# A change to a kernel

A Trainium2 kernel in raw Bass. Each change is traced through the code before it is run; then its result is given, and at the end why.

## The inputs

From the reference program:

~~~python
kernel_name = 'mk_gnn_preln_d4_gnn_r32_900d8f'
~~~

The reference program's inputs, by name, type and shape:

~~~text
x: float32 [256, 512]
src: int32 [4352]
dst: int32 [4352]
edge_weight: float32 [4352]
L0_gnn_W: float32 [512, 512]
L0_gnn_b: float32 [512]
L0_gnn_diffusion_weights: float32 [4]
L1_gnn_Ws: float32 [8, 512, 64]
L1_gnn_Wb: float32 [8, 64]
L1_gnn_a_w: float32 [8, 128]
L1_gnn_a_b: float32 [8]
L2_gnn_W_l: float32 [512, 512]
L2_gnn_b_l: float32 [512]
L2_gnn_W_r: float32 [512, 512]
L2_gnn_gamma: float32 [512]
L2_gnn_beta: float32 [512]
L3_gnn_weight: float32 [512, 512]
~~~

## The kernel

This version passes the check below. Parts that the changes do not touch are left out, as marked.

~~~python
from contextlib import ExitStack
import concourse.bass as bass
from concourse import mybir
ALU = mybir.AluOpType
ACT = mybir.ActivationFunctionType
F32 = mybir.dt.float32
BF16 = mybir.dt.bfloat16
F32R = mybir.dt.float32r
I32 = mybir.dt.int32
P = 128
EPS = 1e-5
SLOPE = 0.2
STEEP = 4.0
NO_EDGE = -1e30
FLOOR = -1e29
TINY = 1e-30
def gnn_program(nc: bass.Bass, x, edges, edge_w, w0, ws, wl_T, wr_T, w3_T, rows, cols, out):
    N, D = x.shape
    E = edge_w.shape[0] * edge_w.shape[1]
    H, DP = 8, 64
    NT = N // P
    KT = D // P
    ET = E // P
    PAIRS = ET // 2
    CHUNKS = [(0, 1), (1, 4), (4, 9), (9, 14), (14, PAIRS)]
    HP = H // 2
    HALF = H // 2
    ZB = 4
    PIECES = [(0, 0, D, 6), (1, 0, D // 2, 7), (1, D // 2, D, 0)]
    CGB = 0
    with ExitStack() as ctx:
        def sb(name, shape, dt=F32):
            return ctx.enter_context(nc.sbuf_tensor(name, shape, dt))
        sems = {}
        def sem(name):
            sems[name] = ctx.enter_context(nc.semaphore(name))
            return sems[name]
# ... lines 38 to 54 left out
        wr_s = ws_s
        w_part = [sb(f"w_{part}", [P, KT, D], F32R) for part in ("high", "low")]
        xT_part = [sb(f"xT_{part}", [P, KT, N], F32R) for part in ("high", "low")]
        THREE = ((0, 0), (0, 1), (1, 0))
        rows_s = sb("rows_s", [P, rows.shape[1]])
# ... lines 60 to 63 left out
        ab_b = rows_s[:, 2 * D + 4:2 * D + 4 + H]
        beta_b = rows_s[:, 2 * D + 4 + H:3 * D + 4 + H]
        a_b = rows_s[:, 3 * D + 4 + H:5 * D + 4 + H].rearrange("p (j n) -> p j n", j=2)
        ident = sb("ident", [P, P])
        eye = sb("eye", [P, NT, N])
        probs = sb("probs", [P, H, NT, N])
        eye_w = {i: probs[:, i - 1] for i in (1, 2)}
        eps_s = sb("eps_s", [P, 1])
        warm = sb("warm", [P, 1])
        prod = [sb("prod", [P, KT, D])[:, :, :], probs[:, 4:8].rearrange("p h t n -> p h (t n)")]
        prod_b = [hs[1][:, j, :] for j in range(2)]
        v_s = sb("v_s", [P, KT + 1, 2, H])
        v_part = [sb(f"v_{part}", [P, KT, 2 * H], F32R) for part in ("high", "low")]
        ident_r = sb("ident_r", [16, 16], F32R)
        wx = sb("wx", [P, NT, H, DP])
        cnt = sb("cnt", [P, NT, N])
        cnt_T = sb("cnt_T", [P, NT, N])
        sym = probs[:, 2]
        poly = [probs[:, 3], wx[:].rearrange("p t h d -> p (t h d)")[:, 0:NT * N].rearrange("p (t n) -> p t n", t=NT), probs[:, 3]]
        cnt_mean = eye
        mask = sb("mask", [P, NT, N])
        weighted_T = cnt_T
        rsum = sb("rsum", [P, NT])
        dinv = sb("dinv", [P, NT])
        dinv_w3 = sb("dinv_w3", [P, NT])
        rsum_w0 = sb("rsum_w0", [P, NT])
        deg = sb("deg", [P, NT])
        deg1 = sb("deg1", [P, NT])
        rdeg = sb("rdeg", [P, NT])
        sum0 = sb("sum0", [P, NT])
        nmean0 = sb("nmean0", [P, NT])
        sq0 = sb("sq0", [P, NT])
        bst = sb("bst", [P, 4, NT, 6])
        bmv = sb("bmv", [P, 4, NT, 2])
        sd = sb("sd", [P, 4, NT])
        rs = sb("rs", [P, 4, NT])
        nmr = sb("nmr", [P, 4, NT])
        hwb = agg2T[:].rearrange("p (t j) n -> p t (j n)", t=NT)
        tu = sb("tu", [P, NT, 2, H])
        tuT = [sb(f"tuT_{part}", [16, N], F32R) for part in ("high", "low")]
        zmax = sb("zmax", [P, NT, H])
        top = sb("top", [P, NT, H])
        smax = sb("smax", [P, NT, H])
        shift = sb("shift", [P, NT, H])
        t4 = sb("t4", [P, NT, H])
        z_s, term = ([buf[:, i].rearrange("p (t n) -> p t n", t=NT) for i in range(ZB)] for buf in (prod[0], w0_s))
        den = sb("den", [P, NT, H])
        rden = sb("rden", [P, NT, H])
        r_s = probs[:, 0:2].rearrange("p h t n -> p (h t) n")
        y_s = probs[:, 2:4].rearrange("p h t n -> p (h t) n")
        bn6 = sb("bn6", [P, KT, 6])
        bn2 = sb("bn2", [P, KT, 2])
        bn_sd = sb("bn_sd", [P, KT])
        bn_rs = sb("bn_rs", [P, KT])
        bn_sc = sb("bn_sc", [P, KT])
        bank = [ctx.enter_context(nc.psum_tensor(f"bank{i}", [P, 512], F32)) for i in range(8)]
        def halves(b):
            return bank[b][:, :].rearrange("p (a n) -> p a n", a=2)
        MIX = 4
        BY_DVE = (3, 5, 7)
        TB = (3, 6, 7)
        for name in ("ld_edges", "ld_ew", "ld_x0", "ld_x1", "ld_w0", "ld_ws", "ld_wl", "ld_wr",
                     "ld_w3", "ld_rows", "ld_cols", "node_ids", "ident_ok", "eye_ok", "eye_w_ok", "x2_beta", "identr_ok", "prod_ok", "zero_ok",
                     "edges_ok", "ew_ok", "hot_ok", "srcw0_ok", "counted", "srcw1_ok", "srcw2_ok",
                     "counts_pe", "cnt_dve", "cnt_act", "cntT_pe", "cntT_ok", "sym_ok", "dinv_ok", "rsum_ok", "y2s_ok",
                     "poly0_ok", "prod1_pe", "poly1_ok", "prod2_pe", "poly2_ok",
                     "mask_ok", "rdeg_ok", "rdegb_pe", "cntmean_ok",
                     "h0T_pe", "h0T_act", "h0T_act2", "hw_pe", "hwb_ok", "mix_pe", "mixrelu_ok", "sum0_ok", "nmean0_ok", "sq0_ok", "rs0_ok",
                     "v_ok", "vb_ok", "h1T_pe", "h1T_hi", "h1T_lo", "ws_hi", "ws_lo", "wr_hi", "wr_lo", "w3_hi", "w3_lo", "l2r_pe", "v_hi", "v_lo", "tu_pe", "tu_ok", "tuT_pe", "tuT_ok", "tuT_lo",
                     "ub_pe", "zmax_ok", "top_ok", "smax_ok", "shift_ok", "wx_pe", "wx_ok",
                     "relu4_ok", "t4_ok", "leaky_ok", "exp_ok", "term_ok", "termT_pe", "probs_act", "probs_dve", "att_pe", "scaled_ok", "x2_ok",
                     "h2T_pe", "h2T_hi", "h2T_lo", "agg2_pe", "agg2_act", "agg2_dve", "l2_pe", "relu_ok", "bn_ok", "bnsd_ok",
                     "bnaff_ok", "y_ok", "yT_pe", "weighed_pe", "wT_ok",
                     "agg3_pe", "agg3_hi", "agg3_lo", "l3_pe", "x_ok", "warm_ok", "stored", "dve_own", "act_own", "pool_own"):
            sem(name)
        for layer in range(4):
            for name in ("mv", "sd", "nmr", "h_act", "h_dve"):
                sem(f"ln{layer}_{name}")
        S = sems
        block = ctx.enter_context(nc.Block())
        @block.sync
        def _(sp):
# ... lines 146 to 149 left out
            sp.dma_start(w0_s[:], w0.rearrange("(k p) n -> p k n", p=P)).then_inc(S["ld_w0"], 16)
            sp.dma_start(rows_s[:], rows.broadcast_to([P, rows.shape[1]])).then_inc(S["ld_rows"], 16)
            sp.dma_start(cols_s[:], cols).then_inc(S["ld_cols"], 16)
            for dst, src, name in ((ws_s, ws, "ld_ws"), (wl_s, wl_T, "ld_wl"), (w3_s, w3_T, "ld_w3"), (wr_s, wr_T, "ld_wr")):
                if name == "ld_wr":
                    sp.wait_ge(S["ws_lo"], 1)
                sp.dma_start(dst[:], src.rearrange("(k p) n -> p k n", p=P)).then_inc(S[name], 16)
            for i, (t, a, b, _) in enumerate(PIECES):
# ... lines 158 to 161 left out
        def _(pool):
            nc.gpsimd.memset(eps_s[:], EPS).then_inc(S["zero_ok"], 1)
            nc.gpsimd.iota(node_id[:], pattern=[[1, N], [0, 2]], base=0, channel_multiplier=0,
                           allow_small_or_imprecise_dtypes=True).then_inc(S["node_ids"], 1)
            nc.gpsimd.memset(ident[:], 0.0).then_inc(S["pool_own"], 1)
            nc.gpsimd.memset(eye[:], 0.0).then_inc(S["pool_own"], 1)
            pool.wait_ge(S["pool_own"], 2)
            pool.wait_ge(S["ld_ew"], 16)
            nc.gpsimd.tensor_copy(ew_part[:, 0, :], ew[:]).then_inc(S["ew_ok"], 1)
            pool.wait_ge(S["ew_ok"], 1)
            nc.gpsimd.tensor_tensor(ew_rest[:, 0, :], ew[:], ew_part[:, 0, :], ALU.subtract).then_inc(S["pool_own"], 1)
            pool.wait_ge(S["pool_own"], 3)
            nc.gpsimd.tensor_copy(ew_part[:, 1, :], ew_rest[:, 0, :]).then_inc(S["ew_ok"], 1)
            pool.wait_ge(S["ew_ok"], 2)
            nc.gpsimd.tensor_tensor(ew_lo32[:], ew_rest[:, 0, :], ew_part[:, 1, :], ALU.subtract).then_inc(S["ew_ok"], 1)
            pool.wait_ge(S["ew_ok"], 3)
            nc.gpsimd.affine_select(out=ident[:], in_=ident[:], compare_op=ALU.not_equal, fill=1.0, base=0,
# ... lines 179 to 183 left out
            def middle_part(c):
                a, b = CHUNKS[c]
                pool.wait_ge(S["hot_ok"], 2 * c + 2)
                nc.gpsimd.tensor_tensor(
                    src_w[1][:, a:b], src_hot[:, a:b],
                    ew_part[:, 1, 2 * a:2 * b].rearrange("p (g i) -> p g i", i=2).unsqueeze(2).broadcast_to([P, b - a, N, 2]),
                    ALU.mult).then_inc(S["srcw1_ok"], 1)
                pool.wait_ge(S["srcw1_ok"], c + 1)
            def score_products(j):
                nc.gpsimd.tensor_tensor(prod[j], ws_s[:], a_b[:, j].unsqueeze(1).broadcast_to([P, KT, D]), ALU.mult
                                        ).then_inc(S["prod_ok"], 1)
                pool.wait_ge(S["prod_ok"], 2 * j + 1)
                nc.gpsimd.tensor_tensor(prod_b[j], wb_b, a_b[:, j], ALU.mult).then_inc(S["prod_ok"], 1)
                pool.wait_ge(S["prod_ok"], 2 * j + 2)
            for c in range(3):
# ... lines 199 to 203 left out
            def low_weights(raw, high_ok, low_ok):
                pool.wait_ge(S[high_ok], 1)
                nc.gpsimd.tensor_tensor(w_part[1][:], raw[:], w_part[0][:].bitcast(F32), ALU.subtract).then_inc(S[low_ok], 1)
                pool.wait_ge(S[low_ok], 1)
            low_weights(ws_s, "ws_hi", "ws_lo")
            middle_part(3)
            middle_part(4)
            for h in range(H):
                pool.wait_ge(S["relu4_ok"], h + 1)
                nc.gpsimd.tensor_tensor(term[h % ZB], term[h % ZB], z_s[h % ZB], ALU.add).then_inc(S["leaky_ok"], 1)
                pool.wait_ge(S["leaky_ok"], h + 1)
            low_weights(wr_s, "wr_hi", "wr_lo")
            for t, name in enumerate(("ln2_h_act", "ln2_h_dve")):
                pool.wait_ge(S[name], 1)
                if t:
                    pool.wait_ge(S["x2_beta"], t)
                nc.gpsimd.tensor_tensor(xs[2][:, t, :], xs[2][:, t, :], beta_b, ALU.add).then_inc(S["x2_beta"], 1)
            low_weights(w3_s, "w3_hi", "w3_lo")
        @block.scalar
        def _(act):
            def layernorm_act(layer):
                act.wait_ge(S[f"ln{layer}_mv"], NT)
                nc.scalar.activation(sd[:, layer, :], bmv[:, layer, :, 1], ACT.Sqrt, bias=eps_s[:, 0:1]).then_inc(S[f"ln{layer}_sd"], 1)
                act.wait_ge(S[f"ln{layer}_nmr"], 1)
                nc.scalar.activation(hs[layer][:, 0, :], xs[layer][:, 0, :], ACT.Relu, bias=nmr[:, layer, 0:1],
                                     scale=rs[:, layer, 0:1]).then_inc(S[f"ln{layer}_h_act"], 1)
            def weight_low(c):
                a, b = CHUNKS[c]
                act.wait_ge(S["hot_ok"], 2 * c + 2)
                for g in range(a, b):
                    for i in range(2):
                        last = nc.scalar.activation(src_w[2][:, g, :, i], src_hot[:, g, :, i], ACT.Copy,
                                                    scale=ew_lo32[:, 2 * g + i:2 * g + i + 1])
                last.then_inc(S["srcw2_ok"], 1)
# ... lines 238 to 257 left out
            for j in range(2):
                act.wait_ge(S["h0T_pe"], j + 1)
                nc.scalar.copy(h0T[:, 2 * j:2 * j + 2, :], halves(4 + j)).then_inc(S["h0T_act"], 1)
            act.wait_ge(S["counts_pe"], 2)
            nc.scalar.copy(cnt[:, 1, :], bank[1][:, 0:N]).then_inc(S["cnt_act"], 1)
            act.wait_ge(S["ld_rows"], 16)
            act.wait_ge(S["eye_ok"], 1)
# ... lines 265 to 268 left out
            act.wait_ge(S["ld_ws"], 16)
            nc.scalar.copy(w_part[0][:], ws_s[:]).then_inc(S["ws_hi"], 1)
            weight_low(4)
            act.wait_ge(S["dinv_ok"], 1)
            for t in range(NT):
                act.wait_ge(S["mix_pe"], t + 1)
                nc.scalar.activation(xs[1][:, t, :], bank[MIX + t][:], ACT.Relu, scale=dinv[:, t:t + 1]).then_inc(S["mixrelu_ok"], 1)
            layernorm_act(1)
            for j in range(2):
                act.wait_ge(S["h1T_pe"], j + 1)
                nc.scalar.copy(xT_part[0][:, 2 * j:2 * j + 2, :], halves(4 + j)).then_inc(S["h1T_hi"], 1)
            nc.scalar.activation(warm[:], eps_s[:], ACT.Exp).then_inc(S["warm_ok"], 1)
            act.wait_ge(S["tuT_pe"], 1)
            nc.scalar.copy(tuT[0][:], bank[3][0:16, 0:N]).then_inc(S["tuT_ok"], 1)
            def steep_side(h):
                act.wait_ge(S["zmax_ok"], NT * h + NT)
                if h >= ZB:
                    act.wait_ge(S["termT_pe"], h - ZB + 1)
                for dt in range(NT):
                    last = nc.scalar.activation(term[h % ZB][:, dt, :], z_s[h % ZB][:, dt, :], ACT.Relu, bias=t4[:, dt, h:h + 1],
                                                scale=STEEP)
                last.then_inc(S["relu4_ok"], 1)
            def exponentials(h):
                act.wait_ge(S["leaky_ok"], h + 1)
                act.wait_ge(S["shift_ok"], h // 2 + 1)
                for dt in range(NT):
                    last = nc.scalar.activation(term[h % ZB][:, dt, :], term[h % ZB][:, dt, :], ACT.Exp, bias=shift[:, dt, h:h + 1],
                                                scale=SLOPE)
                last.then_inc(S["exp_ok"], 1)
            def sources_first(h):
                act.wait_ge(S["termT_pe"], h + 1)
                nc.scalar.copy(probs[:, h], halves(TB[h % len(TB)])).then_inc(S["probs_act"], 1)
            act.wait_ge(S["t4_ok"], 1)
            steep_side(0)
# ... lines 303 to 311 left out
            act.wait_ge(S["wx_pe"], NT)
            nc.scalar.copy(w_part[0][:], wr_s[:]).then_inc(S["wr_hi"], 1)
            layernorm_act(2)
            for j in range(2):
                act.wait_ge(S["h2T_pe"], j + 1)
                nc.scalar.copy(xT_part[0][:, 2 * j:2 * j + 2, :], halves(4 + j)).then_inc(S["h2T_hi"], 1)
            act.wait_ge(S["agg2_pe"], 1)
            nc.scalar.copy(agg2T[:, 0:2, :], halves(0)).then_inc(S["agg2_act"], 1)
            act.wait_ge(S["ld_w3"], 16)
            act.wait_ge(S["l2r_pe"], 1)
            nc.scalar.copy(w_part[0][:], w3_s[:]).then_inc(S["w3_hi"], 1)
            for m in range(KT):
                act.wait_ge(S["l2_pe"], m + 1)
                nc.scalar.activation(r_s[:, m, :], bank[4 + m][:, 0:N], ACT.Relu,
                                     bias=cols_s[:, CGB + m:CGB + m + 1]).then_inc(S["relu_ok"], 1)
                act.wait_ge(S["bn_ok"], m + 1)
                nc.scalar.activation(bn_sd[:, m:m + 1], bn2[:, m, 1:2], ACT.Sqrt, bias=eps_s[:, 0:1]).then_inc(S["bnsd_ok"], 1)
            layernorm_act(3)
            act.wait_ge(S["weighed_pe"], 1)
            nc.scalar.copy(weighted_T[:], halves(2)).then_inc(S["wT_ok"], 1)
            for j in range(2):
                act.wait_ge(S["agg3_pe"], j + 1)
                nc.scalar.copy(xT_part[0][:, 2 * j:2 * j + 2, :], halves(4 + j)).then_inc(S["agg3_hi"], 1)
        @block.vector
        def _(dve):
            own = [0]
            def then(ins):
                own[0] += 1
                ins.then_inc(S["dve_own"], 1)
                dve.wait_ge(S["dve_own"], own[0])
            def layernorm_stats(layer, ready):
                for t in range(NT):
                    ready(t)
                    then(nc.vector.bn_stats(bst[:, layer, t, :], xs[layer][:, t, :]))
                    nc.vector.bn_aggr(bmv[:, layer, t, :], bst[:, layer, t, :]).then_inc(S[f"ln{layer}_mv"], 1)
            def layernorm_apply(layer):
                dve.wait_ge(S[f"ln{layer}_sd"], 1)
                then(nc.vector.reciprocal(rs[:, layer, :], sd[:, layer, :]))
                nc.vector.scalar_tensor_tensor(out=nmr[:, layer, :], in0=bmv[:, layer, :, 0], scalar=-1.0, in1=rs[:, layer, :],
                                               op0=ALU.mult, op1=ALU.mult).then_inc(S[f"ln{layer}_nmr"], 1)
                dve.wait_ge(S[f"ln{layer}_nmr"], 1)
                then(nc.vector.tensor_scalar(hs[layer][:, 1, :], xs[layer][:, 1, :], rs[:, layer, 1:2], nmr[:, layer, 1:2],
                                             ALU.mult, ALU.add))
                nc.vector.tensor_scalar(hs[layer][:, 1, :], hs[layer][:, 1, :], 0.0, None, ALU.max).then_inc(S[f"ln{layer}_h_dve"], 1)
            def one_hot(hot, which, c):
                a, b = CHUNKS[c]
                idx = edges_bf[:, which, 2 * a:2 * b].rearrange("p (g i) -> p g i", i=2)
                nc.vector.tensor_tensor(hot[:, a:b], idx.unsqueeze(2).broadcast_to([P, b - a, N, 2]),
                                        node_id[:].unsqueeze(1).broadcast_to([P, b - a, N, 2]), ALU.is_equal).then_inc(S["hot_ok"], 1)
            def weight_high(c):
                a, b = CHUNKS[c]
                if c + 1 < len(CHUNKS):
                    dve.wait_ge(S["counted"], c + 1)
                else:
                    dve.wait_ge(S["counts_pe"], NT)
                dve.wait_ge(S["srcw1_ok"], c + 1)
                dve.wait_ge(S["srcw2_ok"], c + 1)
                part = ew_part[:, 0, 2 * a:2 * b].rearrange("p (g i) -> p g i", i=2)
                nc.vector.tensor_tensor(src_w[0][:, a:b], src_hot[:, a:b], part.unsqueeze(2).broadcast_to([P, b - a, N, 2]),
                                        ALU.mult).then_inc(S["srcw0_ok"], 1)
            dve.wait_ge(S["ld_edges"], 16)
            then(nc.vector.tensor_copy(edges_bf[:], edges_i[:]))
            dve.wait_ge(S["node_ids"], 1)
            for c in range(len(CHUNKS)):
                one_hot(dst_hot, 1, c)
                one_hot(src_hot, 0, c)
                if c == 2:
                    dve.wait_ge(S["ln0_sd"], 1)
                    then(nc.vector.reciprocal(rs[:, 0, :], sd[:, 0, :]))
                    nc.vector.tensor_tensor(nmr[:, 0, :], nmean0[:], rs[:, 0, :], ALU.mult).then_inc(S["ln0_nmr"], 1)
            dve.wait_ge(S["ew_ok"], 1)
            weight_high(0)
            weight_high(1)
            def score_vectors(j):
                dve.wait_ge(S["prod_ok"], 2 * j + 2)
                nc.vector.tensor_reduce(v_s[:, 0:KT, j, :], prod[j].rearrange("p k (h d) -> p k h d", d=DP),
                                        mybir.AxisListType.X, ALU.add).then_inc(S["v_ok"], 1)
                nc.vector.tensor_reduce(v_s[:, KT, j, :], prod_b[j].rearrange("p (h d) -> p h d", d=DP),
                                        mybir.AxisListType.X, ALU.add).then_inc(S["v_ok"], 1)
            dve.wait_ge(S["counts_pe"], 1)
            nc.vector.tensor_copy(cnt[:, 0, :], bank[0][:, 0:N]).then_inc(S["cnt_dve"], 1)
            dve.wait_ge(S["cntT_pe"], 1)
            dve.wait_ge(S["cnt_dve"], 1)
            dve.wait_ge(S["cnt_act"], 1)
            dve.wait_ge(S["eye_ok"], 1)
            for t in range(NT):
                nc.vector.tensor_tensor(sym[:, t, :], cnt[:, t, :], halves(3)[:, t, :], ALU.add).then_inc(S["cntT_ok"], 1)
            for t in range(NT):
                dve.wait_ge(S["cntT_ok"], t + 1)
                nc.vector.scalar_tensor_tensor(out=sym[:, t, :], in0=sym[:, t, :], scalar=1.0, in1=eye[:, t, :], op0=ALU.min,
                                               op1=ALU.add, accum_out=rsum[:, t:t + 1]).then_inc(S["sym_ok"], 1)
            dve.wait_ge(S["sym_ok"], NT)
            dve.wait_ge(S["ld_rows"], 16)
# ... lines 405 to 410 left out
            for t in range(NT):
                nc.vector.scalar_tensor_tensor(out=poly[0][:, t, :], in0=sym[:, t, :], scalar=dinv_w3[:, t:t + 1], in1=eye_w[2][:, t, :],
                                               op0=ALU.mult, op1=ALU.add).then_inc(S["poly0_ok"], 1)
            nc.vector.tensor_scalar(rsum_w0[:], rsum[:], dw_b[:, 0:1], None, ALU.mult).then_inc(S["y2s_ok"], 1)
            for t in range(NT):
                nc.vector.tensor_scalar(cnt_T[:, t, :], halves(3)[:, t, :], 1.0, 0.0, ALU.mult, ALU.add,
                                        accum_out=deg[:, t:t + 1]).then_inc(S["cntT_ok"], 1)
            dve.wait_ge(S["cntT_ok"], 2 * NT)
            then(nc.vector.tensor_scalar(deg1[:], deg[:], 1.0, None, ALU.max))
            nc.vector.reciprocal(rdeg[:], deg1[:]).then_inc(S["rdeg_ok"], 1)
            dve.wait_ge(S["prod1_pe"], 1)
            dve.wait_ge(S["eye_w_ok"], 2)
            for t in range(NT):
                nc.vector.scalar_tensor_tensor(out=poly[1][:, t, :], in0=halves(4)[:, t, :], scalar=dinv[:, t:t + 1], in1=eye_w[1][:, t, :],
                                               op0=ALU.mult, op1=ALU.add).then_inc(S["poly1_ok"], 1)
            score_vectors(0)
            dve.wait_ge(S["prod2_pe"], 1)
            dve.wait_ge(S["y2s_ok"], 1)
            for t in range(NT):
                nc.vector.scalar_tensor_tensor(out=poly[2][:, t, :], in0=eye[:, t, :], scalar=rsum_w0[:, t:t + 1], in1=halves(5)[:, t, :],
                                               op0=ALU.mult, op1=ALU.add).then_inc(S["poly2_ok"], 1)
            dve.wait_ge(S["hw_pe"], 1)
            nc.vector.tensor_tensor(hwb[:, 0, :], bank[6][:], b0_b, ALU.add).then_inc(S["hwb_ok"], 1)
            dve.wait_ge(S["hw_pe"], 2)
            nc.vector.tensor_tensor(hwb[:, 1, :], bank[7][:], b0_b, ALU.add).then_inc(S["hwb_ok"], 1)
            score_vectors(1)
            dve.wait_ge(S["v_ok"], 4)
            nc.vector.tensor_tensor(v_s[:, KT, 0, :], v_s[:, KT, 0, :], ab_b, ALU.add).then_inc(S["vb_ok"], 1)
            v_f = v_s[:, 0:KT].rearrange("p k j h -> p k (j h)")
            nc.vector.tensor_copy(v_part[0][:], v_f).then_inc(S["v_hi"], 1)
            def residual_0(t):
                dve.wait_ge(S["mixrelu_ok"], t + 1)
                then(nc.vector.tensor_tensor(xs[1][:, t, :], xs[1][:, t, :], xs[0][:, t, :], ALU.add))
            layernorm_stats(1, residual_0)
            dve.wait_ge(S["v_hi"], 1)
            nc.vector.tensor_tensor(v_part[1][:], v_f, v_part[0][:].bitcast(F32), ALU.subtract).then_inc(S["v_lo"], 1)
            layernorm_apply(1)
            weight_high(2)
            for j in range(2):
                dve.wait_ge(S["h1T_hi"], j + 1)
                nc.vector.tensor_tensor(xT_part[1][:, 2 * j:2 * j + 2, :], halves(4 + j), xT_part[0][:, 2 * j:2 * j + 2, :].bitcast(F32),
                                        ALU.subtract).then_inc(S["h1T_lo"], 1)
            weight_high(3)
            dve.wait_ge(S["tu_pe"], 1)
            dve.wait_ge(S["vb_ok"], 1)
            nc.vector.tensor_tensor(tu[:].rearrange("p t j h -> p t (j h)"), bank[3][:, 0:32].rearrange("p (t c) -> p t c", t=NT),
                                    v_s[:, KT].rearrange("p j h -> p (j h)").unsqueeze(1).broadcast_to([P, NT, 2 * H]),
                                    ALU.add).then_inc(S["tu_ok"], 1)
            dve.wait_ge(S["cntT_ok"], 2 * NT)
            nc.vector.tensor_scalar(mask[:], cnt_T[:], 0.0, NO_EDGE, ALU.is_equal, ALU.mult).then_inc(S["mask_ok"], 1)
            dve.wait_ge(S["rdegb_pe"], 1)
            dve.wait_ge(S["eye_w_ok"], 2)
            dve.wait_ge(S["poly2_ok"], NT)
            nc.vector.tensor_tensor(cnt_mean[:], cnt[:], bank[1][:, 0:N].unsqueeze(1).broadcast_to([P, NT, N]), ALU.mult
                                    ).then_inc(S["cntmean_ok"], 1)
            dve.wait_ge(S["ident_ok"], 1)
            nc.vector.tensor_copy(ident_r[:], ident[0:16, 0:16]).then_inc(S["identr_ok"], 1)
            dve.wait_ge(S["tu_ok"], 1)
            nc.vector.tensor_scalar(t4[:], tu[:, :, 0, :], STEEP, None, ALU.mult).then_inc(S["t4_ok"], 1)
            dve.wait_ge(S["tuT_ok"], 1)
            nc.vector.tensor_tensor(tuT[1][:], bank[3][0:16, 0:N], tuT[0][:].bitcast(F32), ALU.subtract).then_inc(S["tuT_lo"], 1)
            def masked_source(h, dt):
                if dt == 0 and h % 2 == 0:
                    dve.wait_ge(S["ub_pe"], h // 2 + 1)
                if dt == 0 and h >= ZB:
                    dve.wait_ge(S["leaky_ok"], h - ZB + 1)
                nc.vector.tensor_tensor_reduce(
                    out=z_s[h % ZB][:, dt, :], in0=halves(4 + h // 2 % 2)[:, h % 2, :], in1=mask[:, dt, :], scale=1.0, scalar=FLOOR,
                    op0=ALU.add, op1=ALU.max, accum_out=zmax[:, dt, h:h + 1]).then_inc(S["zmax_ok"], 1)
            def shifts(g, between=lambda i: None):
                hh = slice(2 * g, 2 * g + 2)
                t_v = tu[:, :, 0, hh]
                dve.wait_ge(S["zmax_ok"], 4 * g + 4)
                nc.vector.tensor_tensor(top[:, :, hh], t_v, zmax[:, :, hh], ALU.add).then_inc(S["top_ok"], 1)
                between(0)
                dve.wait_ge(S["top_ok"], g + 1)
                nc.vector.scalar_tensor_tensor(out=smax[:, :, hh], in0=top[:, :, hh], scalar=SLOPE, in1=top[:, :, hh],
                                               op0=ALU.mult, op1=ALU.max).then_inc(S["smax_ok"], 1)
                between(1)
                dve.wait_ge(S["smax_ok"], g + 1)
                nc.vector.scalar_tensor_tensor(out=shift[:, :, hh], in0=t_v, scalar=SLOPE, in1=smax[:, :, hh],
                                               op0=ALU.mult, op1=ALU.subtract).then_inc(S["shift_ok"], 1)
            def times_counts(h, dt):
                if dt == 0:
                    dve.wait_ge(S["exp_ok"], h + 1)
                nc.vector.tensor_tensor_reduce(
                    out=term[h % ZB][:, dt, :], in0=term[h % ZB][:, dt, :], in1=cnt_T[:, dt, :], scale=1.0, scalar=0.0,
                    op0=ALU.mult, op1=ALU.add, accum_out=den[:, dt, h:h + 1]).then_inc(S["term_ok"], 1)
            def project_1_out(t):
                dve.wait_ge(S["wx_pe"], t + 1)
                nc.vector.tensor_tensor(wx[:, t].rearrange("p h d -> p (h d)"), bank[6 + t][:], wb_b, ALU.add).then_inc(S["wx_ok"], 1)
            def attention_out(half):
                hh = slice(HALF * half, HALF * half + HALF)
# ... lines 504 to 507 left out
                for dt in range(NT):
                    dve.wait_ge(S["att_pe"], NT * half + dt + 1)
                    nc.vector.tensor_tensor(
                        xs[2][:, dt, cols_h].rearrange("p (h d) -> p h d", d=DP), bank[dt][:, cols_h].rearrange("p (h d) -> p h d", d=DP),
                        rden[:, dt, hh].unsqueeze(2).broadcast_to([P, HALF, DP]), ALU.mult).then_inc(S["scaled_ok"], 1)
                for dt in range(NT):
                    dve.wait_ge(S["scaled_ok"], NT * half + dt + 1)
# ... lines 515 to 526 left out
            def sources_first(h):
                dve.wait_ge(S["termT_pe"], h + 1)
                nc.vector.tensor_copy(probs[:, h], halves(TB[h % len(TB)])).then_inc(S["probs_dve"], 1)
# ... lines 530 to 541 left out
                if h == 5:
                    attention_out(0)
            sources_first(H - 1)
            attention_out(1)
            layernorm_stats(2, lambda t: dve.wait_ge(S["x2_ok"], NT + t + 1))
            layernorm_apply(2)
            for j in range(2):
                dve.wait_ge(S["h2T_hi"], j + 1)
                nc.vector.tensor_tensor(xT_part[1][:, 2 * j:2 * j + 2, :], halves(4 + j), xT_part[0][:, 2 * j:2 * j + 2, :].bitcast(F32),
                                        ALU.subtract).then_inc(S["h2T_lo"], 1)
            dve.wait_ge(S["agg2_pe"], 2)
            nc.vector.tensor_copy(agg2T[:, 2:4, :], halves(1)).then_inc(S["agg2_dve"], 1)
            for m in range(KT):
                dve.wait_ge(S["relu_ok"], m + 1)
                then(nc.vector.bn_stats(bn6[:, m, :], r_s[:, m, :]))
                nc.vector.bn_aggr(bn2[:, m, :], bn6[:, m, :]).then_inc(S["bn_ok"], 1)
                dve.wait_ge(S["bnsd_ok"], m + 1)
                one = slice(m, m + 1)
                then(nc.vector.reciprocal(bn_rs[:, one], bn_sd[:, one]))
                then(nc.vector.tensor_tensor(bn_sc[:, one], bn_rs[:, one], cols_s[:, CGB + KT + m:CGB + KT + m + 1], ALU.mult))
                nc.vector.tensor_scalar(y_s[:, m, :], r_s[:, m, :], bn2[:, m, 0:1], bn_sc[:, one], ALU.subtract, ALU.mult
                                        ).then_inc(S["y_ok"], 1)
            def residual_2(t):
                dve.wait_ge(S["yT_pe"], t + 1)
                dve.wait_ge(S["x2_beta"], NT)
                then(nc.vector.tensor_tensor(xs[3][:, t, :], bank[t][:], xs[2][:, t, :], ALU.add))
            layernorm_stats(3, residual_2)
            layernorm_apply(3)
            for j in range(2):
                dve.wait_ge(S["agg3_hi"], j + 1)
                nc.vector.tensor_tensor(xT_part[1][:, 2 * j:2 * j + 2, :], halves(4 + j), xT_part[0][:, 2 * j:2 * j + 2, :].bitcast(F32),
                                        ALU.subtract).then_inc(S["agg3_lo"], 1)
            for i, (t, a, b, out_bank) in enumerate(PIECES):
                dve.wait_ge(S["l3_pe"], i + 1)
                nc.vector.tensor_tensor(xs[4][:, t, a:b], bank[out_bank][:, a:b], xs[3][:, t, a:b], ALU.add).then_inc(S["x_ok"], 1)
        @block.tensor
        def _(pe):
            def project_1(t, a, b):
                for k in range(a, b):
                    for i, (x_part, part) in enumerate(THREE):
                        last = nc.tensor.matmul(bank[6 + t][:], xT_part[x_part][:, k, t * P:(t + 1) * P], w_part[part][:, k, :],
                                                start=(k + i == 0), stop=(k == KT - 1 and i == 2))
                if b == KT:
                    last.then_inc(S["wx_pe"], 1)
            def count_edges(c):
                pe.wait_ge(S["hot_ok"], 2 * c + 2)
                for g in range(*CHUNKS[c]):
                    for i in range(2):
                        for half in range(NT):
                            last = nc.tensor.matmul(bank[half][:, 0:N], src_hot[:, g, half * P:(half + 1) * P, i],
                                                    dst_hot[:, g, :, i], start=(g + i == 0), stop=(g == PAIRS - 1 and i == 1))
                            if g == PAIRS - 1 and i == 1:
                                last.then_inc(S["counts_pe"], 1)
                            elif g == CHUNKS[c][1] - 1 and i == 1 and half == NT - 1:
                                last.then_inc(S["counted"], 1)
            def weigh_edges(a, b):
                for e in range(a, b):
                    for c, (first, _) in enumerate(CHUNKS):
                        if e == a and 2 * CHUNKS[c][1] > a and 2 * first <= a or e == 2 * first:
                            for part in range(3):
                                pe.wait_ge(S[f"srcw{part}_ok"], c + 1)
                    for half in range(NT):
                        for part in range(3):
# ... lines 605 to 609 left out
            def transpose_h(layer, name):
                for t in range(NT):
                    pe.wait_ge(S[f"ln{layer}_" + ("h_act", "h_dve")[t]], 1)
                    for k in range(KT):
                        last = nc.tensor.transpose(halves(4 + k // 2)[:, k % 2, t * P:(t + 1) * P],
                                                   hs[layer][:, t, k * P:(k + 1) * P], ident[:])
                        if t == NT - 1 and k % 2:
                            last.then_inc(S[name], 1)
            def project_0(t, a, b):
                for k in range(a, b):
                    last = nc.tensor.matmul(bank[6 + t][:], h0T[:, k, t * P:(t + 1) * P], w0_s[:, k, :], start=(k == 0), stop=(k == KT - 1))
                if b == KT:
                    last.then_inc(S["hw_pe"], 1)
            def row_of(bank_ap, col_of):
                for t in range(NT):
                    last = nc.tensor.matmul(bank_ap[:, t * P:(t + 1) * P], col_of(t).broadcast_to([P, P]), ident[:], start=True, stop=True)
                return last
            def sym_times(mat, out_halves):
                for m in range(NT):
                    for k in range(NT):
                        last = nc.tensor.matmul(out_halves[:, m, :], sym[:, k, m * P:(m + 1) * P], mat[:, k, :], start=(k == 0), stop=(k == NT - 1))
                return last
            def aggregate_T(layer, mat, banks, name):
                for k in range(KT):
                    for t in range(NT):
                        last = nc.tensor.matmul(halves(banks[k // 2])[:, k % 2, :], hs[layer][:, t, k * P:(k + 1) * P], mat[:, t, :],
                                                start=(t == 0), stop=(t == NT - 1))
                    if k % 2:
                        last.then_inc(S[name], 1)
# ... lines 639 to 656 left out
            pe.wait_ge(S["rdeg_ok"], 1)
            row_of(bank[1], lambda t: rdeg[:, t:t + 1]).then_inc(S["rdegb_pe"], 1)
            project_0(1, 0, 2)
            pe.wait_ge(S["poly1_ok"], NT)
# ... lines 661 to 663 left out
            for t in range(NT):
                for k in range(NT):
                    if t == 0:
                        pe.wait_ge(S["hwb_ok"], k + 1)
                    last = nc.tensor.matmul(bank[MIX + t][:], poly[2][:, k, t * P:(t + 1) * P], hwb[:, k, :], start=(k == 0), stop=(k == NT - 1))
                last.then_inc(S["mix_pe"], 1)
            weigh_edges(0, 8)
            transpose_h(1, "h1T_pe")
            weigh_edges(8, 10)
            pe.wait_ge(S["h1T_hi"], 2)
            pe.wait_ge(S["h1T_lo"], 2)
            pe.wait_ge(S["v_lo"], 1)
            for t in range(NT):
                for k in range(KT):
                    for i, (x_part, part) in enumerate(THREE):
                        last = nc.tensor.matmul(bank[3][:, 16 * t:16 * t + 16], xT_part[x_part][:, k, t * P:(t + 1) * P], v_part[part][:, k],
                                                start=(k + i == 0), stop=(k == KT - 1 and i == 2))
            last.then_inc(S["tu_pe"], 1)
            pe.wait_ge(S["ws_hi"], 1)
            pe.wait_ge(S["ws_lo"], 1)
            project_1(0, 0, 1)
            pe.wait_ge(S["tu_ok"], 1)
            for t in range(NT):
                last = nc.tensor.transpose(bank[3][0:16, t * P:(t + 1) * P], tu[:, t].rearrange("p j h -> p (j h)"), ident[:])
            last.then_inc(S["tuT_pe"], 1)
            project_1(0, 1, 2)
            pe.wait_ge(S["tuT_lo"], 1)
            pe.wait_ge(S["identr_ok"], 1)
            def source_rows(g):
                for r in range(2):
                    row = H + 2 * g + r
                    for part in range(2):
                        last = nc.tensor.matmul(halves(4 + g % 2)[:, r, :], ident_r[:, row:row + 1].broadcast_to([16, P]), tuT[part][:],
                                                start=(part == 0), stop=(part == 1))
                last.then_inc(S["ub_pe"], 1)
            source_rows(0)
            source_rows(1)
            def wait_probs(h):
                if h in BY_DVE:
                    pe.wait_ge(S["probs_dve"], sum(i <= h for i in BY_DVE))
                else:
                    pe.wait_ge(S["probs_act"], sum(i <= h for i in range(H) if i not in BY_DVE))
            def transpose_terms(h):
                pe.wait_ge(S["term_ok"], NT * h + NT)
                if h >= len(TB):
                    wait_probs(h - len(TB))
                elif h:
                    pe.wait_ge(S["wx_ok"], h)
                for dt in range(NT):
                    for st in range(NT):
                        last = nc.tensor.transpose(halves(TB[h % len(TB)])[:, st, dt * P:(dt + 1) * P], term[h % ZB][:, dt, st * P:(st + 1) * P],
                                                   ident[:])
                last.then_inc(S["termT_pe"], 1)
            def attend(h):
                wait_probs(h)
                for dt in range(NT):
                    for st in range(NT):
                        last = nc.tensor.matmul(bank[dt][:, h * DP:(h + 1) * DP], probs[:, h, st, dt * P:(dt + 1) * P],
                                                wx[:, st, h, :], start=(st == 0), stop=(st == NT - 1))
                    if h % HALF == HALF - 1:
                        last.then_inc(S["att_pe"], 1)
            project_1(0, 2, KT)
            pe.wait_ge(S["zmax_ok"], 4)
            source_rows(2)
            project_1(1, 0, 2)
            pe.wait_ge(S["zmax_ok"], 8)
            source_rows(3)
            project_1(1, 2, 3)
            transpose_terms(0)
            project_1(1, 3, KT)
            transpose_terms(1)
            weigh_edges(10, 12)
            pe.wait_ge(S["wx_ok"], NT)
            pe.wait_ge(S["cntmean_ok"], 1)
# ... lines 738 to 747 left out
            pe.wait_ge(S["h2T_lo"], 2)
            pe.wait_ge(S["wr_hi"], 1)
            pe.wait_ge(S["wr_lo"], 1)
            for m in range(KT):
                for k in range(KT):
                    for i, (x_part, part) in enumerate(THREE):
                        last = nc.tensor.matmul(bank[4 + m][:, 0:N], w_part[part][:, k, m * P:(m + 1) * P], xT_part[x_part][:, k, :],
                                                start=(k + i == 0), stop=False)
            last.then_inc(S["l2r_pe"], 1)
            pe.wait_ge(S["agg2_act"], 1)
            pe.wait_ge(S["agg2_dve"], 1)
# ... lines 759 to 774 left out
            aggregate_T(3, weighted_T, (4, 5), "agg3_pe")
            pe.wait_ge(S["w3_hi"], 1)
            pe.wait_ge(S["w3_lo"], 1)
            for t, a, b, out_bank in PIECES:
                for k in range(KT):
# ... lines 780 to 786 left out
def kernel(x, src, dst, edge_weight, L0_gnn_W, L0_gnn_b, L0_gnn_diffusion_weights, L1_gnn_Ws, L1_gnn_Wb, L1_gnn_a_w,
# ... lines 788 to 791 left out
    def a(v):
        return np.asarray(v)
# ... lines 794 to 811 left out
    ins = [nc.dram_tensor(k, v.shape, mybir.dt.from_np(v.dtype), kind="ExternalInput").ap() for k, v in arrays.items()]
    out = nc.dram_tensor("out", x.shape, F32, kind="ExternalOutput").ap()
# ... lines 814 to 817 left out
~~~

## The check

Each version is built for the chip and then run in the instruction-level simulator with its race detector on. The run must end, and the outputs must be finite and agree with the reference within bounds. A version can fail by a data race, a semaphore race, a deadlock, NaN or inf, wrong values, a read of memory that it has not written, or a refusal by the build. The simulator fills memory that was never written with NaN and refuses most reads of bytes that still belong to an earlier tile.

## Change 1, to the kernel above

~~~diff
--- before.py
+++ after.py
@@ -73,7 +73,8 @@
         prod = [sb("prod", [P, KT, D])[:, :, :], probs[:, 4:8].rearrange("p h t n -> p h (t n)")]
         prod_b = [hs[1][:, j, :] for j in range(2)]
         v_s = sb("v_s", [P, KT + 1, 2, H])
-        v_part = [sb(f"v_{part}", [P, KT, 2 * H], F32R) for part in ("high", "low")]
+        v_part = [sb(f"v_{part}", [P, KT + 1, 2 * H], F32R) for part in ("high", "low")]
+        ones_r = sb("ones_r", [1, N], F32R)
         ident_r = sb("ident_r", [16, 16], F32R)
         wx = sb("wx", [P, NT, H, DP])
         cnt = sb("cnt", [P, NT, N])
@@ -100,6 +101,7 @@
         nmr = sb("nmr", [P, 4, NT])
         hwb = agg2T[:].rearrange("p (t j) n -> p t (j n)", t=NT)
         tu = sb("tu", [P, NT, 2, H])
+        tuT_s = sb("tuT_s", [2 * H, N])
         tuT = [sb(f"tuT_{part}", [16, N], F32R) for part in ("high", "low")]
         zmax = sb("zmax", [P, NT, H])
         top = sb("top", [P, NT, H])
@@ -119,6 +121,7 @@
         bank = [ctx.enter_context(nc.psum_tensor(f"bank{i}", [P, 512], F32)) for i in range(8)]
         def halves(b):
             return bank[b][:, :].rearrange("p (a n) -> p a n", a=2)
+        TU = 0
         MIX = 4
         BY_DVE = (3, 5, 7)
         TB = (3, 6, 7)
@@ -129,7 +132,7 @@
                      "poly0_ok", "prod1_pe", "poly1_ok", "prod2_pe", "poly2_ok",
                      "mask_ok", "rdeg_ok", "rdegb_pe", "cntmean_ok",
                      "h0T_pe", "h0T_act", "h0T_act2", "hw_pe", "hwb_ok", "mix_pe", "mixrelu_ok", "sum0_ok", "nmean0_ok", "sq0_ok", "rs0_ok",
-                     "v_ok", "vb_ok", "h1T_pe", "h1T_hi", "h1T_lo", "ws_hi", "ws_lo", "wr_hi", "wr_lo", "w3_hi", "w3_lo", "l2r_pe", "v_hi", "v_lo", "tu_pe", "tu_ok", "tuT_pe", "tuT_ok", "tuT_lo",
+                     "v_ok", "vb_ok", "h1T_pe", "h1T_hi", "h1T_lo", "ws_hi", "ws_lo", "wr_hi", "wr_lo", "w3_hi", "w3_lo", "l2r_pe", "v_hi", "v_lo", "tu_pe", "tu_ok", "tuT_pe", "tuT_ok", "tuT_lo", "tuT_copy", "ones_ok",
                      "ub_pe", "zmax_ok", "top_ok", "smax_ok", "shift_ok", "wx_pe", "wx_ok",
                      "relu4_ok", "t4_ok", "leaky_ok", "exp_ok", "term_ok", "termT_pe", "probs_act", "probs_dve", "att_pe", "scaled_ok", "x2_ok",
                      "h2T_pe", "h2T_hi", "h2T_lo", "agg2_pe", "agg2_act", "agg2_dve", "l2_pe", "relu_ok", "bn_ok", "bnsd_ok",
@@ -279,7 +282,8 @@
                 nc.scalar.copy(xT_part[0][:, 2 * j:2 * j + 2, :], halves(4 + j)).then_inc(S["h1T_hi"], 1)
             nc.scalar.activation(warm[:], eps_s[:], ACT.Exp).then_inc(S["warm_ok"], 1)
             act.wait_ge(S["tuT_pe"], 1)
-            nc.scalar.copy(tuT[0][:], bank[3][0:16, 0:N]).then_inc(S["tuT_ok"], 1)
+            nc.scalar.copy(tuT[0][:], bank[3][0:2 * H, 0:N]).then_inc(S["tuT_ok"], 1)
+            nc.scalar.copy(tuT_s[:], bank[3][0:2 * H, 0:N]).then_inc(S["tuT_copy"], 1)
             def steep_side(h):
                 act.wait_ge(S["zmax_ok"], NT * h + NT)
                 if h >= ZB:
@@ -436,7 +440,8 @@
             score_vectors(1)
             dve.wait_ge(S["v_ok"], 4)
             nc.vector.tensor_tensor(v_s[:, KT, 0, :], v_s[:, KT, 0, :], ab_b, ALU.add).then_inc(S["vb_ok"], 1)
-            v_f = v_s[:, 0:KT].rearrange("p k j h -> p k (j h)")
+            dve.wait_ge(S["vb_ok"], 1)
+            v_f = v_s[:].rearrange("p k j h -> p k (j h)")
             nc.vector.tensor_copy(v_part[0][:], v_f).then_inc(S["v_hi"], 1)
             def residual_0(t):
                 dve.wait_ge(S["mixrelu_ok"], t + 1)
@@ -451,11 +456,6 @@
                 nc.vector.tensor_tensor(xT_part[1][:, 2 * j:2 * j + 2, :], halves(4 + j), xT_part[0][:, 2 * j:2 * j + 2, :].bitcast(F32),
                                         ALU.subtract).then_inc(S["h1T_lo"], 1)
             weight_high(3)
-            dve.wait_ge(S["tu_pe"], 1)
-            dve.wait_ge(S["vb_ok"], 1)
-            nc.vector.tensor_tensor(tu[:].rearrange("p t j h -> p t (j h)"), bank[3][:, 0:32].rearrange("p (t c) -> p t c", t=NT),
-                                    v_s[:, KT].rearrange("p j h -> p (j h)").unsqueeze(1).broadcast_to([P, NT, 2 * H]),
-                                    ALU.add).then_inc(S["tu_ok"], 1)
             dve.wait_ge(S["cntT_ok"], 2 * NT)
             nc.vector.tensor_scalar(mask[:], cnt_T[:], 0.0, NO_EDGE, ALU.is_equal, ALU.mult).then_inc(S["mask_ok"], 1)
             dve.wait_ge(S["rdegb_pe"], 1)
@@ -465,10 +465,14 @@
                                     ).then_inc(S["cntmean_ok"], 1)
             dve.wait_ge(S["ident_ok"], 1)
             nc.vector.tensor_copy(ident_r[:], ident[0:16, 0:16]).then_inc(S["identr_ok"], 1)
+            nc.vector.tensor_scalar(ones_r[:], cnt[0:1, 0, :], 0.0, 1.0, ALU.mult, ALU.add).then_inc(S["ones_ok"], 1)
+            dve.wait_ge(S["tuT_ok"], 1)
+            nc.vector.tensor_tensor(tuT[1][:], bank[3][0:2 * H, 0:N], tuT[0][:].bitcast(F32), ALU.subtract).then_inc(S["tuT_lo"], 1)
+            dve.wait_ge(S["tu_pe"], 1)
+            nc.vector.tensor_copy(tu[:].rearrange("p t j h -> p t (j h)"), bank[TU][:, 0:NT * 2 * H].rearrange("p (t c) -> p t c", t=NT)
+                                  ).then_inc(S["tu_ok"], 1)
             dve.wait_ge(S["tu_ok"], 1)
             nc.vector.tensor_scalar(t4[:], tu[:, :, 0, :], STEEP, None, ALU.mult).then_inc(S["t4_ok"], 1)
-            dve.wait_ge(S["tuT_ok"], 1)
-            nc.vector.tensor_tensor(tuT[1][:], bank[3][0:16, 0:N], tuT[0][:].bitcast(F32), ALU.subtract).then_inc(S["tuT_lo"], 1)
             def masked_source(h, dt):
                 if dt == 0 and h % 2 == 0:
                     dve.wait_ge(S["ub_pe"], h // 2 + 1)
@@ -551,16 +555,20 @@
                                         ALU.subtract).then_inc(S["h2T_lo"], 1)
             dve.wait_ge(S["agg2_pe"], 2)
             nc.vector.tensor_copy(agg2T[:, 2:4, :], halves(1)).then_inc(S["agg2_dve"], 1)
-            for m in range(KT):
-                dve.wait_ge(S["relu_ok"], m + 1)
-                then(nc.vector.bn_stats(bn6[:, m, :], r_s[:, m, :]))
-                nc.vector.bn_aggr(bn2[:, m, :], bn6[:, m, :]).then_inc(S["bn_ok"], 1)
+            def norm_features(m):
                 dve.wait_ge(S["bnsd_ok"], m + 1)
                 one = slice(m, m + 1)
                 then(nc.vector.reciprocal(bn_rs[:, one], bn_sd[:, one]))
                 then(nc.vector.tensor_tensor(bn_sc[:, one], bn_rs[:, one], cols_s[:, CGB + KT + m:CGB + KT + m + 1], ALU.mult))
                 nc.vector.tensor_scalar(y_s[:, m, :], r_s[:, m, :], bn2[:, m, 0:1], bn_sc[:, one], ALU.subtract, ALU.mult
                                         ).then_inc(S["y_ok"], 1)
+            for m in range(KT):
+                dve.wait_ge(S["relu_ok"], m + 1)
+                then(nc.vector.bn_stats(bn6[:, m, :], r_s[:, m, :]))
+                nc.vector.bn_aggr(bn2[:, m, :], bn6[:, m, :]).then_inc(S["bn_ok"], 1)
+                if m:
+                    norm_features(m - 1)
+            norm_features(KT - 1)
             def residual_2(t):
                 dve.wait_ge(S["yT_pe"], t + 1)
                 dve.wait_ge(S["x2_beta"], NT)
@@ -673,20 +681,16 @@
             pe.wait_ge(S["h1T_hi"], 2)
             pe.wait_ge(S["h1T_lo"], 2)
             pe.wait_ge(S["v_lo"], 1)
-            for t in range(NT):
-                for k in range(KT):
-                    for i, (x_part, part) in enumerate(THREE):
-                        last = nc.tensor.matmul(bank[3][:, 16 * t:16 * t + 16], xT_part[x_part][:, k, t * P:(t + 1) * P], v_part[part][:, k],
-                                                start=(k + i == 0), stop=(k == KT - 1 and i == 2))
-            last.then_inc(S["tu_pe"], 1)
+            for k in range(KT):
+                for i, (x_part, part) in enumerate(THREE):
+                    nc.tensor.matmul(bank[3][0:2 * H, 0:N], v_part[part][:, k], xT_part[x_part][:, k, :], start=(k + i == 0), stop=False)
+            pe.wait_ge(S["ones_ok"], 1)
+            for part in range(2):
+                last = nc.tensor.matmul(bank[3][0:2 * H, 0:N], v_part[part][0:1, KT], ones_r[:], start=False, stop=(part == 1))
+            last.then_inc(S["tuT_pe"], 1)
             pe.wait_ge(S["ws_hi"], 1)
             pe.wait_ge(S["ws_lo"], 1)
             project_1(0, 0, 1)
-            pe.wait_ge(S["tu_ok"], 1)
-            for t in range(NT):
-                last = nc.tensor.transpose(bank[3][0:16, t * P:(t + 1) * P], tu[:, t].rearrange("p j h -> p (j h)"), ident[:])
-            last.then_inc(S["tuT_pe"], 1)
-            project_1(0, 1, 2)
             pe.wait_ge(S["tuT_lo"], 1)
             pe.wait_ge(S["identr_ok"], 1)
             def source_rows(g):
@@ -697,6 +701,10 @@
                                                 start=(part == 0), stop=(part == 1))
                 last.then_inc(S["ub_pe"], 1)
             source_rows(0)
+            pe.wait_ge(S["tuT_copy"], 1)
+            for t in range(NT):
+                last = nc.tensor.transpose(bank[TU][:, 2 * H * t:2 * H * (t + 1)], tuT_s[:, t * P:(t + 1) * P], ident[0:2 * H, 0:2 * H])
+            last.then_inc(S["tu_pe"], 1)
             source_rows(1)
             def wait_probs(h):
                 if h in BY_DVE:
@@ -722,7 +730,7 @@
                                                 wx[:, st, h, :], start=(st == 0), stop=(st == NT - 1))
                     if h % HALF == HALF - 1:
                         last.then_inc(S["att_pe"], 1)
-            project_1(0, 2, KT)
+            project_1(0, 1, KT)
             pe.wait_ge(S["zmax_ok"], 4)
             source_rows(2)
             project_1(1, 0, 2)
~~~

### Trace

1. Hunks in order.
   - `v_part` grows to `[P, KT + 1, 16]`; new `ones_r` is [1, 256] F32R.
   - New `tuT_s` is [16, 256] F32; `TU = 0` names bank 0; new semaphores are `tuT_copy` and `ones_ok`.
   - ACT: a second copy reads bank 3 into `tuT_s`.
   - DVE: `v_f` covers all of `v_s`, behind a `vb_ok` wait; the bias add into `tu` is removed.
   - DVE: adds `ones_r`, moves the `tuT[1]` subtract up, copies bank 0 into `tu`, then computes `t4`.
   - DVE: batch norm is split, with `norm_features(m - 1)` one trip late.
   - PE: forms `tuT` directly in bank 3 with a K=1 bias matmul, transposes `tuT_s` into bank 0 after `source_rows(0)`, and regroups `project_1(0, ...)`.

2. Are the values of the direct `tuT` right? The old form gave [128 nodes, 16] per t, transposed later. The new form uses `v_part[part][:, k]` ([128, 16]) as stationary and `xT_part[x_part][:, k, :]` ([128, 256]) as moving, so the output is [16, 256] and equals the transpose. Four k times three products make 12 matmuls; `start` is true only at k=0, i=0. For k=1, i=0 the sum is 1, so it accumulates. The two bias matmuls use `start=False` and add row `v_part[.][0:1, KT]` times ones. The old bias used `v_s[:, KT]` on every partition. It comes from `wb_b`, `a_b` and `ab_b`; `rows_s` is loaded by a broadcast, so partition 0 holds the same row. The formula holds.

3. Does `v_part` index KT have a writer before the read? `dve.wait_ge(S["v_ok"], 4)` covers all four reductions. The bias add increments `vb_ok`, the new `dve.wait_ge(S["vb_ok"], 1)` follows, and only then does the copy into `v_part[0]` read `v_f`. `v_hi` is waited on before the subtract into `v_part[1]`, and PE waits for `v_lo` at 1. The DVE read-after-write cases are closed by semaphores.

4. `ones_r`: `cnt[0:1, 0, :]` was written behind `counts_pe`, and DVE waited for `cnt_dve` before `sym`. The counts are finite, so x*0+1 gives 1. The output is F32R, one partition from partition 0, and 256 columns fit in one bank. PE waits for `ones_ok` before the K=1 matmuls. That operand is written, and its type matches the F32R stationary.

5. Can `ones_ok` deadlock? DVE reaches it after `h1T_lo`, `weight_high(3)`, the mask, `rdegb_pe`, `poly2_ok` and `ident_ok`. `rdegb_pe` is issued on PE well before `h1T_pe`. `weight_high(3)` needs `counted` 4 (early PE), `srcw1_ok` 4 (Pool, after `ws_hi` from ACT) and `srcw2_ok` 4 (ACT). The visible `weight_low(4)` precedes ACT's h1 copies; its chunk-3 counterpart is among the lines left out. No printed wait there depends on PE passing `ones_ok`.

6. The rest of the cycle: PE increments `tuT_pe`; ACT copies and increments `tuT_ok`, then `tuT_copy`; DVE subtracts and increments `tuT_lo`, then waits for `tu_pe`. PE meanwhile runs `project_1(0, 0, 1)`, passes `tuT_lo`, runs `source_rows(0)`, waits for `tuT_copy`, transposes, and increments `tu_pe`. DVE then gives `t4_ok`, for which ACT waits only after both copies. There is no loop.

7. Is bank 0 free for `TU`? Its counts were read by DVE before `cnt_dve`; the later `ones_ok`, awaited by PE, orders that read before the transposes. Each transpose takes [16, 128] to [128, 16] with `ident[0:16, 0:16]`, at columns 0..15 and 16..31. DVE reads 32 columns after `tu_pe`, matching "(t c)" with c=16. `attend(0)` writes bank 0 only after probabilities that depend on `t4`, hence on that read. Lines 639 to 656 are left out, so any other use of bank 0 there is not judged. The printed uses close.

8. Does `project_1` still cover every k? For t=0 it is (0,1), then (1,KT); `start` is at k=0 only and `wx_pe` fires at b=KT. Coverage is 0..3 without repetition.

9. Batch norm. Trip m=0: wait `relu_ok` 1, stats, aggregate (`bn_ok` 1). ACT then does sqrt 0 (`bnsd_ok` 1) and relu 1. Trip m=1: wait `relu_ok` 2, stats, aggregate, then `norm_features(0)` waits for `bnsd_ok` 1. Trip m=3 normalises 2; the trailing call normalises 3 at `bnsd_ok` 4. ACT never waits for `y_ok`, so the delay cannot block it. `bn2[:, m]` is ordered by `bn_ok` through ACT's sqrt. The skew closes.

10. The neighbours of the added ACT copy. ACT issues `nc.scalar.copy(tuT[0][:], bank[3][0:2 * H, 0:N]).then_inc(S["tuT_ok"], 1)`, then at once `nc.scalar.copy(tuT_s[:], bank[3][0:2 * H, 0:N])`. DVE waits only for `tuT_ok` and then reads `bank[3][0:2 * H, 0:N]` in the subtract. What orders that read against ACT's second read? `tuT_copy` is awaited only by PE; no DVE line waits for it. ACT does not wait for `tuT_lo` either. Both accesses cover partitions 0..15, quadrant 0 of bank 3, for 256 columns, and both start when the first copy ends.

11. Is read against read harmless? As a plain memory race it would be. The Trainium skill, page "PSUM — Partial Sum Buffer", says two different engines on one bank and quadrant at once raise a collision, and explicitly includes a ScalarE read with a VectorE read, with wrong data returned. Before the change only one ACT read existed, and DVE's followed it, so the pair was ordered. The other printed ACT and DVE pairs take separate banks (`halves(0)` against `halves(1)` for `agg2T`) or follow each other through a semaphore. Whether the detector reports a read pair is not shown; by the chip's rule it is a conflict.

12. Later reuse of bank 3: `transpose_terms(0)` waits for `term_ok`, behind ACT's later work and DVE's subtract, so both reads are over. Space grows by about 2.1 KiB per partition; the total cannot be formed because buffer declarations are left out.

13. Weighing: arithmetic, semaphore counts, first writers and progress all close. The one open place is bank 3, where ACT's `tuT_s` copy and DVE's `tuT[1]` subtract are unordered and overlap on almost any schedule. The forecast is a PSUM bank conflict, with the reservation that a detector indifferent to read pairs would let this version through.

Verdict before the run: it fails with a data race (chance of passing: 44 in 100).

### Result

The version failed with a data race.

~~~text
PsumBankConflict: PSUM bank conflict (core 0): DVE READ(bank3) and the earlier Activation READ(bank3) both use PSUM bank 3, partitions 0-31, and nothing orders them: the earlier instruction is Activation instruction #58 and engine DVE is only synchronized with Activation instructions through #57.
Prior Instruction I-244 : ACT TensorCopy out=[dt.float32@tuT_s_set:[[256, 16], [1, 256]]] in=[dt.float32@bank3_set:[[512, 16], [1, 256]]]  update:S[tuT_copy]++1
Current Instruction I-484 : DVE TensorTensor wait:S[tuT_ok]>=1 out=[dt.float32r@tuT_low_set:[[256, 16], [1, 256]]] in=[dt.float32@bank3_set:[[512, 16], [1, 256]], dt.float32@tuT_high_set:[[256, 16], [1, 256]]] op=AluOpType.subtract  update:S[tuT_lo]++1
~~~

## Trying a fix

Steps 10 and 11 found it. I-244, Activation #58, is the bank 3 copy into `tuT_s`; I-484 is the subtract, whose `tuT_ok` wait reaches only #57. DVE also needs `tuT_copy` before reading; this keeps both ACT copies early. No second such pair is printed.

~~~diff
--- before.py
+++ after.py
@@ -468,4 +468,5 @@
             nc.vector.tensor_scalar(ones_r[:], cnt[0:1, 0, :], 0.0, 1.0, ALU.mult, ALU.add).then_inc(S["ones_ok"], 1)
             dve.wait_ge(S["tuT_ok"], 1)
+            dve.wait_ge(S["tuT_copy"], 1)
             nc.vector.tensor_tensor(tuT[1][:], bank[3][0:2 * H, 0:N], tuT[0][:].bitcast(F32), ALU.subtract).then_inc(S["tuT_lo"], 1)
             dve.wait_ge(S["tu_pe"], 1)
~~~

The added wait places DVE's read of bank 3 after ACT's second copy. ACT issues that copy with no wait beyond `tuT_pe`, so no cycle arises, and the count of `tuT_copy` stays 1 with two waiters. No space is added. The reservation is a fault hidden behind this one: an unseen use of bank 0, or the later batch norm skew. The printed uses close, so passing is likely. Chance of passing: 87 in 100.

The patched version passed the check.

The run confirms that the wait on `tuT_copy` ends the bank 3 conflict and that no second fault was hidden behind it; the patched version was not run on a chip. It cures the fault and keeps every part of the change. It gives up the overlap of DVE's subtract with ACT's second copy, which was the fault. Another place to mend, not tried, is ACT, with a wait on `tuT_lo` before the copy into `tuT_s`.

## Why change 1 failed

The deciding rule is that of the Trainium skill's PSUM page: two engines on one bank and quadrant at once collide, two reads included; the checker reports such a pair, two reads included, where nothing orders them. Before the change, `tuT_ok` followed ACT's one read of the `tuT` values in bank 3. A run on a chip would be harmed where the reads overlap: the page reports the error on 20 of 20 executes, with readers mostly getting wrong data. This kernel on a chip: not run.

The trace in hindsight. Step 10 decided it, and step 11 supplied the bank rule. The recount of the arithmetic agrees: 4 times 3 gives 12 matmuls, and the added space is 128 + 1024 + 1024 = 2176 bytes per partition, about 2.1 KiB. The result settles the doubt left in steps 11 and 13: the checker does report a pair of reads. Step 5 rested partly on the left-out chunk-3 counterpart of `weight_low(4)`, and step 7 left bank 0 open over lines left out; the patched version keeps bank 0 as `TU` and the wait on `ones_ok`, and it passed. The trace named no second fault, and the run showed none.

To carry over. When a change adds a second read of a PSUM bank behind an instruction whose semaphore already releases another engine onto that bank, check that a semaphore orders the added read against the other engine's access, before it or after it, wherever both touch the same quadrant of the bank: two reads from different engines that are not ordered conflict there, too.
